# A change to a kernel

A Trainium2 kernel in raw Bass. Each change is traced through the code before it is run; then its result is given, and at the end why.

## The inputs

From the reference program:

~~~python
kernel_name = 'mk_conv_preact_d4_conv_nchw128_r2_4c5b57'
~~~

The reference program's inputs, by name, type and shape:

~~~text
x: float32 [16, 64, 32, 32]
L0_conv_W_in: float32 [128, 64]
L0_conv_conv_w: float32 [64, 1, 4]
L0_conv_conv_b: float32 [64]
L0_conv_W_xproj: float32 [8, 64]
L0_conv_W_dt: float32 [64, 4]
L0_conv_b_dt: float32 [64]
L0_conv_A_log: float32 [64, 2]
L0_conv_D_param: float32 [64]
L0_conv_W_out: float32 [64, 64]
L0_conv_ln_g: float32 [64]
L0_conv_ln_b: float32 [64]
L1_conv_gamma: float32 [64]
L1_conv_beta: float32 [64]
L1_conv_w_lbp: float32 [64, 64, 3, 3]
L1_conv_w_1x1: float32 [64, 64, 1, 1]
L1_conv_b_1x1: float32 [64]
L2_conv_w1: float32 [32, 64]
L2_conv_b1: float32 [32]
L2_conv_a1: float32 []
L2_conv_w2: float32 [32, 64]
L2_conv_b2: float32 [32]
L2_conv_a2: float32 []
L2_conv_wa: float32 [64, 64]
L2_conv_ba: float32 [64]
L2_conv_aa: float32 []
L3_conv_theta_s: float32 [64, 2]
L3_conv_w_dw: float32 [64]
L3_conv_w_pw: float32 [64, 64]
~~~

## The kernel

This version passes the check below. Parts that the changes do not touch are left out, as marked.

~~~python
import numpy as np
import concourse.bass as bass
from concourse import mybir
from concourse.alu_op_type import AluOpType as ALU
from contextlib import ExitStack
F32 = mybir.dt.float32
F32R = mybir.dt.float32r
BF16 = mybir.dt.bfloat16
ACT = mybir.ActivationFunctionType
AX = mybir.AxisListType
P = 128
IMAGES, C, HH, WW = 16, 64, 32, 32
L = HH * WW
HALF = L // 2
PAIRS = IMAGES // 2
# ... lines 16 to 22 left out
MATS = (["e12", "batch", "mean64", "wout"] + ["bc%d" % n for n in range(2 * STATE)]
        + ["w11", "wpw", "wa", "ba", "ident"])
# ... lines 25 to 44 left out
    def link(self, ins):
        self.k += 1
        ins.then_inc(self.sem, 1)
        self.eng.wait_ge(self.sem, self.base + self.k)
# ... lines 49 to 55 left out
def need(eng, sem, value):
    if not (isinstance(value, int) and value <= 0):
        eng.wait_ge(sem, value)
# ... lines 59 to 62 left out
def build(nc, x, pack, out):
    with ExitStack() as ctx:
        def sb(name, shape, dt=F32):
            return ctx.enter_context(nc.sbuf_tensor(name, shape, dt))
        X = sb("X", [P, PAIRS, L])
        W = sb("W", [P, NPACK])
        RA = sb("RA", [P, PAIRS, L])
# ... lines 70 to 78 left out
        IB = sb("IB", [P, P], BF16)
        PS = ctx.enter_context(nc.psum_tensor("PS", [P, 8, HALF], F32))
        def mat(name, w=P):
            return W[:, OFF[name]:OFF[name] + w]
        def col(name, n=P):
            return W[0:n, OFF[name]:OFF[name] + 1]
        def bank(n):
            return PS[:, n, :]
        def two(n):
            return PS[:, n:n + 2, :].rearrange("p a b -> p (a b)")
        def pair(t, p):
            if isinstance(p, int):
                return t[:, p, :]
            return t[:, bass.ds(p, 1), :].rearrange("p a n -> p (a n)")
        def half(t, p, h):
            if isinstance(p, int):
                return t[:, p, h * HALF:(h + 1) * HALF]
            return t[:, bass.ds(p, 1), h * HALF:(h + 1) * HALF].rearrange("p a n -> p (a n)")
# ... lines 97 to 133 left out
        XS = RA
# ... lines 135 to 142 left out
        tE = temp(0)
        tU = temp(1)
        tM = temp(2)
# ... lines 146 to 171 left out
              for t in (RB[:, 8 * L:10 * L], RB[:, 10 * L:12 * L], EX)]
        V = [v.rearrange("p (c m) -> p c m", c=CHUNKS)
             for v in (RA[:, 4, :], RB[:, 12 * L:13 * L], RB[:, 13 * L:14 * L])]
        GB = [RB[:, 14 * L:15 * L], RA[:, 5, :], RA[:, 6, :]]
        OT = [RA[:, 7, 0:HALF], RA[:, 7, HALF:L]]
        EQ, EF = [[RA[:, i, h * HALF:(h + 1) * HALF] for h in range(2)] for i in (0, 2)]
        ZEARLY = [R[:, i * L:(i + 1) * L] for i in (5, 6)]
        ZLATE = [WS[:, i, :] for i in range(2)]
        def parts_of(q):
            return ZEARLY if isinstance(q, int) and q < 2 else ZLATE
        def product(p, h):
            return bank(7 if isinstance(p, int) and (p, h) == (PAIRS - 1, 1) else 5)
        SLOTS1 = 9
        FILLS = {5: (3, 7), 6: (0, 12), 7: (0, 13)}
        def fills_at(p, slot):
            first, count = FILLS[p]
            start = sum(c for q, (_, c) in FILLS.items() if q < p)
            return [start + j for j in range(count) if first + j * (SLOTS1 - first) // count == slot]
        STEPS = [(0, 0), (1, 0), (0, 1), (1, 1)] + [(j, par) for j in range(2, CHUNKS) for par in range(2)]
        LAST = [2, 3] + list(range(5, 2 * CHUNKS, 2))
        NMOVES = 12
        CG = 16
        D = RB[:, 0:PAIRS * L].rearrange("p (c g) -> p c g", c=C)
        AM = [[RB[:, PAIRS * L + (2 * n + a) * CG * P:PAIRS * L + (2 * n + a + 1) * CG * P]
               .rearrange("p (c m) -> p c m", c=CG) for a in range(2)] for n in range(2)]
        D1 = [EX[:, i * HALF:(i + 1) * HALF] for i in range(2)]
        HAT = [EX[:, i * HALF:(i + 1) * HALF].rearrange("p (c y) -> p c y", c=CG) for i in range(4)]
        HATV = W[:, OFF["e12"]:OFF["e12"] + HALF].rearrange("p (c y) -> p c y", c=CG)
        HATP = W[:, OFF["bc0"]:OFF["bc0"] + HALF].rearrange("p (c y) -> p c y", c=CG)
        E = RA.rearrange("p b n -> p (b n)").rearrange("p (x g c) -> p x g c", g=4, c=C)
        S3 = RB[:, 0:PAIRS * L].rearrange("p (b n) -> p b n", b=PAIRS)
        IN_A, IN_B, IN_C, IN_D, GN1, BN1, GN2A, GN2B, GN3A, GN3B = range(10)
# ... lines 204 to 210 stand in the diff
            s_mm s_read m_ready
            mrow_mm m_copied t_mm p_ready pv_done first_added add_done add_dve sum_mm ln_sum rec_done acc_read x2_done
            g3_dve g3_act hat_done hat_pool am_zero am_dve am_act tr_mm tr_act tr_dve s1_mm s1_copied s2_mm s2_copied
            bk_mm bk_act bk_dve pw_mm res_done stored""".split()
        s = {n: ctx.enter_context(nc.semaphore(n)) for n in names}
        x_in = [ctx.enter_context(nc.semaphore("x_in%d" % p)) for p in range(PAIRS)]
        block = ctx.enter_context(nc.Block())
        xd = x.rearrange("(p two) c h w -> (two c) p (h w)", two=2)
        od = out.rearrange("(p two) c h w -> (two c) p (h w)", two=2)
        def transposed_out(copy, n):
            q, xb = divmod(n, 8)
            src = bank(2 + n % 4).rearrange("p (x a c) -> p x a c", x=4, a=2)
            dst = D.rearrange("p c (q a x) -> p q x a c", q=2, a=2)[:, q, 4 * xb:4 * xb + 4]
            for a in range(2):
                last = copy(dst[:, :, a], src[:, :, a])
            return last
        def back_out(copy, n):
            q, xb = divmod(n, 8)
            src = bank(n % 4).rearrange("p (x b y) -> p x b y", x=4, b=4)
            dst = S3[:, 4 * q:4 * q + 4, :].rearrange("p b (y x) -> p x b y", x=WW)[:, 4 * xb:4 * xb + 4]
            return copy(dst, src)
        @block.sync
        def _(sp):
            for p in range(PAIRS):
                sp.dma_start(X[:, p, :], xd[:, p, :]).then_inc(x_in[p], 16)
                if p == 0:
                    sp.dma_start(W[:, NLATE:NPACK], pack[:, NLATE:NPACK]).then_inc(s["packed_early"], 16)
            sp.dma_start(W[:, 0:NLATE], pack[:, 0:NLATE]).then_inc(s["packed"], 16)
            taps9 = pack[:, NPACK:NPACK + 9 * P].rearrange("p (t m) -> p t m", t=9)
            low_a, low_b = taps9[OF_A, :, 0:C], taps9[OF_B, :, C:P]
            sp.dma_start(WC[OF_A, 0:3], low_a[:, 0:3]).then_inc(s["wc_in"], 16)
            sp.dma_start(WC[OF_B, 0:3], low_b[:, 3:6]).then_inc(s["wc_in"], 16)
# ... lines 243 to 254 left out
            def stacked(q, b):
                need(sp, s["t_mm"], 32 * q - 64)
                if isinstance(q, int) and q == 2:
# ... lines 258 to 260 left out
                for src, places in ((zh, ((0, 32), (0, 64))), (zl, ((64,), (32,)))):
                    if src is zl:
# ... lines 263 to 292 left out
            for h in range(2):
                sp.wait_ge(s["res_done"], 2 * PAIRS - 1 + h)
                sp.dma_start(half(od, PAIRS - 1, h), half(X, PAIRS - 1, h)).then_inc(s["stored"], 16)
            sp.wait_ge(s["stored"], 16 * (PAIRS + 1))
        @block.vector
        def _(v):
            ch = Chain(v, s["dve_step"])
            link = ch.link
            def coefs_stat(lo=0, hi=PAIRS):
# ... lines 302 to 305 left out
                link(v.tensor_tensor(SQ[:, lo:hi], mean, mean, ALU.mult))
                v.tensor_tensor(var, var, SQ[:, lo:hi], ALU.add).then_inc(s["stat_ready"], 1)
            def coefs_var(nth, lo=0, hi=PAIRS):
                v.wait_ge(s["group_mm"], nth + 1)
                both = PS[:, 7, 0:2 * (hi - lo)].rearrange("p (a b) -> p a b", b=2)
                link(v.tensor_copy(GS[:, lo:hi, 0], both[:, :, 0]))
                link(v.tensor_tensor(SQ[:, lo:hi], both[:, :, 0], GS[:, lo:hi, 0], ALU.mult))
                v.scalar_tensor_tensor(VAR[:, lo:hi], both[:, :, 1], EPS, SQ[:, lo:hi], ALU.add, ALU.subtract)\
                    .then_inc(s["var_ready"], 1)
            def coefs_shift(nth, lo=0, hi=PAIRS):
# ... lines 316 to 319 left out
                v.scalar_tensor_tensor(SH[:, lo:hi], GS[:, lo:hi, 0], -1.0, SC[:, lo:hi], ALU.mult, ALU.mult)\
# ... lines 321 to 326 left out
            def stats(p, h):
                if isinstance(p, int):
                    return v.bn_stats(BST[:, p, h, :], half(X, p, h))
                return v.bn_stats(BST[:, bass.ds(p, 1), h, :].rearrange("p a k -> p (a k)"), half(X, p, h))
# ... lines 331 to 341 left out
            def taps(p, b):
                v.wait_ge(s["tap_done"], p + 1)
                xp = two(2 * b)
                for j in (1, 2, 3):
                    i = v.scalar_tensor_tensor(AC[b][:, j:L], xp[:, 0:L - j], col("cw%d" % (3 - j)),
                                               AC[b][:, j:L], ALU.mult, ALU.add)
# ... lines 348 to 370 left out
            taps(2, 0)
            coefs_var(IN_D, 6, PAIRS)
            taps(3, 1)
            coefs_shift(IN_D, 6, PAIRS)
            taps(4, 0)
            v.wait_ge(s["exp_a"], 1)
            link(v.tensor_scalar(ANEG, AEXP, -1.0, None, ALU.mult))
            taps(5, 1)
            v.wait_ge(s["wdt_mm"], 1)
            v.tensor_copy(WDT[:, :], PS[:, 6, 0:P]).then_inc(s["setup_done"], 1)
            taps(6, 0)
            taps(7, 1)
            v.wait_ge(s["packed"], 16)
            link(v.tensor_copy(IB[:, :], mat("ident")))
            for par in range(2):
                q = slice(par * C, (par + 1) * C)
                o = slice(OFF["wout"] + par * C, OFF["wout"] + (par + 1) * C)
                link(v.tensor_reduce(MEANO[q], W[q, o], AX.X, ALU.add))
                link(v.tensor_scalar(MEANO[q], MEANO[q], 1.0 / C, None, ALU.mult))
                i = v.tensor_scalar(W[q, o], W[q, o], MEANO[q], None, ALU.subtract)
                if par:
                    i.then_inc(s["wout_done"], 1)
                else:
                    link(i)
            v.wait_ge(s["prelu_in"], 6 * 16)
            link(v.tensor_scalar(OMA, A12, -1.0, 1.0, ALU.mult, ALU.add))
            link(v.tensor_tensor(AB, A12, B12, ALU.mult))
            link(v.tensor_scalar(mat("wpw"), mat("wpw"), col("wdw"), None, ALU.mult))
            def soft(p, h):
                n = 2 * p + h
                v.wait_ge(s["u_done"], n + 1)
                v.scalar_tensor_tensor(tE[h], bank(0), -1.0, tE[h], ALU.add, ALU.subtract)\
# ... lines 403 to 409 stand in the diff
            def scan(p, h):
                n = 2 * p + h
                v.wait_ge(s["b_read"], n + 1)
                v.wait_ge(s["da_done"], n + 1)
                for j in range(STATE):
                    first = 0.0 if h == 0 else tB[0][j][:, HALF - 1:HALF]
                    i = v.tensor_tensor_scan(tB[h][j], tA[h][j], bank(1 + j), first, ALU.mult, ALU.add)
                i.then_inc(s["scan_done"], 1)
            def outputs(p, h):
                n = 2 * p + h
                v.wait_ge(s["scan_done"], n + 1)
                v.wait_ge(s["c_mm"], n + 1)
                v.tensor_tensor(tAB[h], PS[:, 3:5, :], tBB[h], ALU.mult).then_inc(s["c_read"], 1)
            def skip(p, h):
                n = 2 * p + h
                v.wait_ge(s["c_read"], n + 1)
                v.scalar_tensor_tensor(tA[h][0], half(XS, p, h), col("dpar"), tA[h][0], ALU.mult, ALU.add)\
                    .then_inc(s["hc_done"], 1)
            def norm(p, h):
                n = 2 * p + h
                v.wait_ge(s["r_done"], n + 1)
                v.tensor_tensor(product(p, h), product(p, h), tR[h], ALU.mult).then_inc(s["normed0"], 1)
            def residual0(p, h):
                n = 2 * p + h
                v.wait_ge(s["normed0"], n + 1)
                v.scalar_tensor_tensor(half(X, p, h), product(p, h), col("lng"), half(X, p, h), ALU.mult, ALU.add)\
                    .then_inc(s["blk0_done"], 1)
            def output_last():
                v.wait_ge(s["hc_done"], 2 * PAIRS)
                v.wait_ge(s["o_mm"], 2 * PAIRS - 2)
                link(v.tensor_tensor(tY[1], tA[1][0], tA[1][1], ALU.add))
                v.tensor_tensor(tY[1], tY[1], half(ZS, PAIRS - 1, 1), ALU.mult).then_inc(s["y_last"], 1)
            def turn(p, h, lead=True, lag=True, tail=False):
                inputs(p, h)
                scan(p, h)
                outputs(p, h)
                skip(p, h)
                if tail:
                    output_last()
                if lead:
                    soft(p + 1, h)
                if lag:
                    norm(*before(p, h))
# ... lines 453 to 460 stand in the diff
                turn(p, 1)
            turn(PAIRS - 1, 0, lead=False)
            turn(PAIRS - 1, 1, lead=False, tail=True)
            norm(PAIRS - 1, 1)
            residual0(PAIRS - 1, 1)
            v.wait_ge(s["sums_done"], 2 * PAIRS)
            v.tensor_tensor(MV, XSUM[:, :, 0, :], XSUM[:, :, 1, :], ALU.add).then_inc(s["stat_ready"], 1)
            coefs_var(GN1)
            coefs_shift(GN1)
            b0, b1 = BM[:, 0, :], BM[:, 1, :]
            link(v.tensor_tensor(MV, MV, SC.unsqueeze(2).to_broadcast([P, PAIRS, 2]), ALU.mult))
            v.tensor_tensor(b1, MV[:, :, 1], SC, ALU.mult)
            link(v.tensor_tensor(b0, MV[:, :, 0], SH, ALU.add))
            link(v.tensor_tensor(SQ, b0, MV[:, :, 0], ALU.add))
            link(v.tensor_tensor(SQ, SQ, SH, ALU.mult))
            link(v.tensor_tensor(b1, b1, SQ, ALU.add))
            v.tensor_reduce(BS, BM, AX.X, ALU.add).then_inc(s["stat_ready"], 1)
            v.wait_ge(s["group_mm"], BN1 + 1)
            mean, msq = PS[:, 7, 0:1], PS[:, 7, 1:2]
            link(v.tensor_copy(BT[:, 0:1], mean))
            link(v.tensor_tensor(BT[:, 2:3], mean, BT[:, 0:1], ALU.mult))
            v.scalar_tensor_tensor(BT[:, 3:4], msq, EPS, BT[:, 2:3], ALU.add, ALU.subtract)\
                .then_inc(s["var_ready"], 1)
            link(v.tensor_scalar(SHG, SH, BT[:, 0:1], col("gamma"), ALU.subtract, ALU.mult))
            v.wait_ge(s["root_done"], BN1 + 1 - GN1)
            v.tensor_scalar(SB, SC, BT[:, 4:5], col("gamma"), ALU.mult, ALU.mult)
            v.tensor_scalar(TB, SHG, BT[:, 4:5], col("beta"), ALU.mult, ALU.add).then_inc(s["coef_ready"], 1)
            v.wait_ge(s["coef_ready"], BN1 + 1)
            def relu(p, b, h):
                v.wait_ge(s["moved_odd" if p % 2 else "moved_even"], 64 * (p // 2) + 64)
                q = slice(h * HALF, (h + 1) * HALF)
                v.wait_ge(s["conv_mm"], 2 * p + h + 1)
                v.scalar_tensor_tensor(YF[b][:, q], bank(h), 0.0, GF[b][:, q], ALU.max, ALU.add)\
                    .then_inc(s["y1_done"], 1)
            def add_half(p, h, first=4):
                v.wait_ge(s["w1_mm"], 2 * p + h + 1)
                v.scalar_tensor_tensor(half(X, p, h), bank(first + h), col("b11"), half(X, p, h),
# ... lines 498 to 505 left out
            def operands(q, h):
# ... lines 507 to 509 left out
                v.scalar_tensor_tensor(EF[h], bank(6 + h), OMA, EQ[h], ALU.mult, ALU.add).then_inc(s["zf_done"], 1)
            def biased(q, c):
                v.wait_ge(s["asm_mm"], 2 * q + c + 1)
                ba = mat("ba").unsqueeze(1).to_broadcast([P, CHUNKS // 2, P])
# ... lines 514 to 517 left out
            def negative(q, b, c):
                v.wait_ge(s["asm_done"], 2 * q + c + 1)
                v.tensor_scalar(v_chunks(b, c), bank(6 + c), 0.0, col("aa"), ALU.min, ALU.mult)\
# ... lines 521 to 539 left out
            def scaled(p, h):
                v.wait_ge(s["acc_read"], 2 * p + h + 1)
                v.wait_ge(s["rec_done"], 2 * p + h + 1)
                link(v.tensor_tensor(bank(6 + h), bank(6 + h), OT[h], ALU.mult))
            def residual(p, h):
                v.tensor_tensor(half(X, p, h), bank(6 + h), half(X, p, h), ALU.add).then_inc(s["x2_done"], 1)
# ... lines 546 to 551 left out
            def attend(p, b, lead=True, lag=True, v0=9, extra={}):
                for n in range(2 * CHUNKS):
# ... lines 554 to 573 left out
                    if lag:
# ... lines 575 to 582 left out
            v.tensor_scalar(inner(UB[0])[OF_B], X[OF_B, 0, :].rearrange("p (y x) -> p y x", y=HH),
                            SB[OF_B, 0:1], TB[OF_B, 0:1], ALU.mult, ALU.add).then_inc(s["ub_first"], 1)
# ... lines 585 to 625 left out
            attend(0, 0, lag=False, v0=7, extra={1: lambda: add_half(7, 0, 0), 2: lambda: add_half(7, 1, 0),
# ... lines 627 to 632 left out
            grid = mat("grid", WW).unsqueeze(1).to_broadcast([P, CG, WW])
            def hat(g, a):
                w = HAT[2 * min(g, 1) + a]
                tv = mat(("thy", "thx")[a], C)[:, g * CG:(g + 1) * CG].unsqueeze(2).to_broadcast([P, CG, WW])
                link(v.tensor_tensor(HATV, grid, tv, ALU.add))
                link(v.tensor_scalar(w, HATV, -1.0, 1.0, ALU.mult, ALU.add))
# ... lines 639 to 650 left out
            def normed3(p):
                v.tensor_scalar(G3[:, p, :], X[:, p, :], SC[:, p:p + 1], SH[:, p:p + 1], ALU.mult, ALU.add)\
# ... lines 653 to 701 left out
                if n in (0, 1):
                    place(1, (2 * n, 2 * n + 1))
                if n in (2, 7):
                    hat(2 + n // 7, 1)
                if n in (5, 6, 9, 10):
                    at = 2 * (n % 4 - 1)
                    place(1 + n // 4, (at, at + 1))
            for n in range(1, 16, 2):
                v.wait_ge(s["bk_mm"], n + 1)
                back_out(v.tensor_copy, n).then_inc(s["bk_dve"], 1)
            with v.Fori(0, PAIRS // 2) as k:
                for j in range(4):
                    v.wait_ge(s["pw_mm"], 4 * k + j + 1)
                    v.tensor_tensor(half(X, 2 * k + j // 2, j % 2), bank(4 + j),
                                    half(X, 2 * k + j // 2, j % 2), ALU.add).then_inc(s["res_done"], 1)
        @block.scalar
        def _(a):
            act = a.activation
            ch = Chain(a, s["act_step"])
            link = ch.link
            a.wait_ge(s["packed_early"], 16)
            act(AEXP, W[:, OFF["al0"]:OFF["al0"] + STATE], ACT.Exp).then_inc(s["exp_a"], 1)
            a.preload_act_table_set("silu_and_others")
            def first(p, b):
                a.wait_ge(s["xz_mm"], 2 * p + 1)
                need(a, s["silux_done"], p - 1)
                act(AC[b], two(2 * b), ACT.Identity, bias=col("cb"), scale=col("cw3")).then_inc(s["tap_done"], 1)
                a.wait_ge(s["xz_mm"], 2 * p + 2)
                act(pair(ZS, p), two(4), ACT.Silu).then_inc(s["siluz_done"], 1)
            def second(p, b):
                a.wait_ge(s["taps_done"], p + 1)
                act(pair(XS, p), AC[b], ACT.Silu).then_inc(s["silux_done"], 1)
# ... lines 734 to 743 stand in the diff
                a.wait_ge(s["dta_read"], n + 1)
                act(tE[h], tE[h], ACT.Exp, scale=-1.0).then_inc(s["e_done"], 1)
                a.wait_ge(s["e_done"], n + 1)
                need(a, s["nd_done"], n)
                need(a, s["ln_done"], n)
                act(bank(0), tE[h], ACT.Identity, bias=ONE).then_inc(s["u_done"], 1)
            first(0, 0)
            first(1, 1)
            second(0, 0)
            with a.Fori(1, PAIRS // 2) as k:
                first(2 * k, 0)
                second(2 * k - 1, 1)
                first(2 * k + 1, 1)
                second(2 * k, 0)
            a.wait_ge(s["silux_done"], PAIRS - 1)
            soft_parts(0, 0)
            second(PAIRS - 1, 1)
            a.preload_act_table_set("natural_log_exp_and_others")
            a.wait_ge(s["setup_done"], 1)
            def soft_log(p, h):
                n = 2 * p + h
                a.wait_ge(s["nd_done"], n + 1)
                need(a, s["b_read"], n - 1)
# ... lines 767 to 773 stand in the diff
                i.then_inc(s["da_done"], 1)
            def square(p, h):
                n = 2 * p + h
                a.wait_ge(s["o_mm"], n + 1)
                need(a, s["v_mm"], n - 1)
                act(tQ[h], product(p, h), ACT.Square).then_inc(s["sq_done"], 1)
            def inverse_sd(p, h):
                n = 2 * p + h
                a.wait_ge(s["v_mm"], n + 1)
                need(a, s["blk0_done"], n - 1)
                link(act(tR[h], bank(6), ACT.Ln, bias=EPSC))
                act(tR[h], tR[h], ACT.Exp, scale=-0.5).then_inc(s["r_done"], 1)
            def root(nth, lo=0, hi=PAIRS):
                a.wait_ge(s["var_ready"], nth + 1)
                src, dst = (BT[:, 3:4], BT[:, 4:5]) if nth == BN1 else (VAR[:, lo:hi], SC[:, lo:hi])
                link(act(dst, src, ACT.Ln))
                act(dst, dst, ACT.Exp, scale=-0.5).then_inc(s["root_done"], 1)
            def sums0(p, h):
                a.wait_ge(s["blk0_done"], 2 * p + h + 1)
                for k, (dead, func) in enumerate(((XS, ACT.Copy), (ZS, ACT.Square))):
                    if isinstance(p, int):
                        total = XSUM[:, p, h, k:k + 1]
                    else:
                        total = XSUM[:, bass.ds(p, 1), h, k:k + 1].rearrange("p a k -> p (a k)")
                    i = act(half(dead, p, h), half(X, p, h), func, scale=(1.0 / L, 1.0 / 32)[k], accum_out=total)
                i.then_inc(s["sums_done"], 1)
            def turn(p, h, lead=True, lag=True):
                if lag:
                    square(*before(p, h))
                if lead:
                    soft_parts(p + 1, h)
                    soft(p + 1, h)
                if lag:
                    inverse_sd(*before(p, h))
                if lead or h == 0:
                    grow(*after(p, h))
                if lead:
                    soft_log(p + 1, h)
                if not isinstance(p, int) or p > 0:
                    sums0(p - 1, h)
            soft(0, 0)
# ... lines 815 to 822 stand in the diff
            turn(1, 1)
            with a.Fori(2, PAIRS - 1) as p:
                ch.enter(p - 2, 2)
                turn(p, 0)
                turn(p, 1)
                ch.leave(PAIRS - 3)
            turn(PAIRS - 1, 0, lead=False)
            turn(PAIRS - 1, 1, lead=False)
            square(PAIRS - 1, 1)
            inverse_sd(PAIRS - 1, 1)
            sums0(PAIRS - 1, 0)
            sums0(PAIRS - 1, 1)
            root(GN1)
            root(BN1)
            def shifts(p):
                b = p % 2
                rows = slice(PW, PW * PW)
                to = slice(0, (PW - 1) * PW)
                for u, done, src, dst in ((UA, "ua_done", OF_A, OF_B), (UB, "ub_done", OF_B, OF_A)):
                    flat = u[b].rearrange("p a c -> p (a c)")
                    a.wait_ge(s[done], p + 1 if done == "ua_done" else p)
                    a.dma_start(flat[dst, to], flat[src, rows])\
                        .then_inc(s["shifted_odd" if b else "shifted_even"], 16)
            def natural(p, u, of, done):
                need(a, s["conv_mm"], 2 * p - 2)
                act(inner(u[p % 2])[of], X[of, p, :].rearrange("p (y x) -> p y x", y=HH), ACT.Identity,
                    scale=SB[of, p:p + 1], bias=TB[of, p:p + 1]).then_inc(s[done], 1)
            a.wait_ge(s["edges_done"], 3)
            a.wait_ge(s["coef_ready"], BN1 + 1)
            natural(0, UA, OF_A, "ua_done")
            for p in range(1, 6):
                natural(p, UA, OF_A, "ua_done")
                natural(p, UB, OF_B, "ub_done")
# ... lines 856 to 872 left out
            def probs(p, n):
                j, par = STEPS[n]
                slot = PT[j % SLOTS][par]
                if par == 0:
# ... lines 877 to 879 left out
                    elif isinstance(p, int) and p == PAIRS - 1 and j >= SLOTS + 2:
# ... lines 881 to 886 left out
            def max_rows(q, b, par):
                for h in range(2):
                    a.wait_ge(s["mrow_mm"], 4 * q + 2 * par + h + 1)
                    act(stack(b, par, 0)[96:98, h * HALF:(h + 1) * HALF], PS[96:98, 6 + h, :],
                        ACT.Copy).then_inc(s["m_copied"], 1)
            def product_out(p, h):
                a.wait_ge(s["pv_done"], 2 * CHUNKS * p + 2 * CHUNKS - 1 + h)
                if isinstance(p, int) and p == PAIRS - 1:
# ... lines 895 to 902 left out
            def attend(p, b, lead=True, lag=True, extra={}):
                for n in range(2 * CHUNKS):
# ... lines 905 to 913 left out
                    if n == 3:
                        if lag:
# ... lines 916 to 918 left out
                    if n == 4:
                        if lead:
                            relu_part(p + 2, 1)
                        if lag:
# ... lines 923 to 926 left out
                    if n in (6, 7) and lag:
# ... lines 928 to 939 left out
            attend(0, 0, lag=False, extra={15: lambda: root(GN2B, 3, PAIRS)})
# ... lines 941 to 990 left out
        def _(g):
# ... lines 992 to 997 left out
            def normal(p):
                need(g, s["xz_mm"], 2 * p - 2)
                g.tensor_scalar(G[p % 2], X[:, p, :], SC[:, p:p + 1], SH[:, p:p + 1], ALU.mult, ALU.add)\
                    .then_inc(s["g_ready"], 1)
            def add_bias(p):
                g.wait_ge(s["g_ready"], p + 1)
                g.tensor_scalar(X[:, p, :], X[:, p, :], 1.0, col("lnb"), ALU.mult, ALU.add).then_inc(s["xb_done"], 1)
            power(IN_A, 0, 1)
            g.wait_ge(s["coef_ready"], IN_A + 1)
            normal(0)
            power(IN_B, 1, 3)
            g.wait_ge(s["coef_ready"], IN_B + 1)
            normal(1)
            add_bias(0)
            normal(2)
            power(IN_C, 3, 6)
            add_bias(1)
            g.wait_ge(s["coef_ready"], IN_C + 1)
            normal(3)
            add_bias(2)
            normal(4)
            power(IN_D, 6, PAIRS)
            add_bias(3)
            normal(5)
            add_bias(4)
            g.wait_ge(s["coef_ready"], IN_D + 1)
            normal(6)
            add_bias(5)
            normal(7)
            add_bias(6)
            add_bias(7)
            def soft(p, h):
                n = 2 * p + h
                g.wait_ge(s["ln_done"], n + 1)
# ... lines 1032 to 1038 stand in the diff
                g.wait_ge(s["hc_done"], n + 1)
                need(g, s["o_mm"], n - 1)
                link(g.tensor_tensor(tY[h], tA[h][0], tA[h][1], ALU.add))
# ... lines 1042 to 1048 stand in the diff
            output(0, 1)
            soft(1, 1)
            output(1, 0)
            with g.Fori(2, PAIRS) as p:
                ch.enter(p - 2, 4)
                soft(p, 0)
                output(p - 1, 1)
                soft(p, 1)
                output(p, 0)
                ch.leave(PAIRS - 2)
            g.wait_ge(s["sums_done"], 10)
            for edge in (PLANES[:, :, 0, :], PLANES[:, :, PW - 1, :], PLANES[:, :, 1:PW - 1, 0:PW:PW - 1]):
                g.memset(edge, 0.0).then_inc(s["edges_done"], 1)
            g.wait_ge(s["coef_ready"], BN1 + 1)
            def g1(p):
                need(g, s["moved_odd" if p % 2 else "moved_even"], 64 * (p // 2))
                g.tensor_scalar(GI[p % 2], X[:, p, :], SC[:, p:p + 1], SH[:, p:p + 1], ALU.mult, ALU.add)\
                    .then_inc(s["g1_ready"], 1)
            for p in range(5):
                g1(p)
            def normed(q):
                need(g, s["asm_mm"], 2 * q - 4)
                m = min(q, PAIRS - 1)
                g.tensor_scalar(GB[q % 3], X[:, m, :], SC[:, m:m + 1], SH[:, m:m + 1], ALU.mult, ALU.add)\
                    .then_inc(s["gb_ready"], 1)
            def low_z(q):
                for h in range(2):
                    g.wait_ge(s["hi_done"], 2 * q + h + 1)
                    if h == 0:
                        need(g, s["stack_in"], 16 * NMOVES * q)
                    cols = slice(h * HALF, (h + 1) * HALF)
                    zh, zl = parts_of(q)
                    g.tensor_tensor(zl[:, cols], EF[h], zh[:, cols], ALU.subtract).then_inc(s["lo_done"], 1)
# ... lines 1082 to 1129 left out
            grid = mat("grid", WW).unsqueeze(1).to_broadcast([P, CG, WW])
# ... lines 1131 to 1135 left out
            for gr in (2, 3):
                tv = mat("thy", C)[:, gr * CG:(gr + 1) * CG].unsqueeze(2).to_broadcast([P, CG, WW])
                g.wait_ge(s["am_act"], 4 * gr)
                link(g.tensor_tensor(HATP, grid, tv, ALU.add))
                link(g.tensor_scalar(HAT[2], HATP, 0.0, 1.0, ALU.min, ALU.mult))
                link(g.tensor_scalar(HATP, HATP, 0.0, 1.0, ALU.max, ALU.mult))
                g.tensor_tensor(HAT[2], HAT[2], HATP, ALU.subtract).then_inc(s["hat_pool"], 1)
                g.wait_ge(s["hat_pool"], gr - 1)
        @block.tensor
        def _(t):
            mm = t.matmul
            def group(nth, lo=0, hi=PAIRS):
                t.wait_ge(s["stat_ready"], nth + 1)
                if nth == BN1:
                    i = mm(PS[:, 7, 0:2], mat("batch"), BS)
                else:
                    i = mm(PS[:, 7, 0:2 * (hi - lo)], mat("pairs"), MV[:, lo:hi].rearrange("p a b -> p (a b)"))
                i.then_inc(s["group_mm"], 1)
            def project_x(p):
# ... lines 1155 to 1157 left out
                for h in range(2):
                    i = mm(bank(2 * b + h), mat("winx"), G[b][:, h * HALF:(h + 1) * HALF])
                i.then_inc(s["xz_mm"], 1)
            def project_z(p):
                b = p % 2
                need(t, s["siluz_done"], p)
                for h in range(2):
                    i = mm(bank(4 + h), mat("winz"), G[b][:, h * HALF:(h + 1) * HALF])
# ... lines 1166 to 1182 left out
            mm(PS[:, 6, 0:P], W[0:2 * RANK, OFF["dtl"]:OFF["dtl"] + P],
# ... lines 1184 to 1187 left out
            t.wait_ge(s["setup_done"], 1)
            t.wait_ge(s["silux_done"], 1)
            def dt(p, h):
                n = 2 * p + h
                need(t, s["dt_read"], n)
                mm(bank(7), WDT[:, :], half(XS, p, h)).then_inc(s["dt_mm"], 1)
            def states(p, h, o):
                n = 2 * p + h
                need(t, s["c_read" if o else "scan_done"], n)
                for j in range(STATE):
                    i = mm(bank(1 + 2 * o + j), mat("bc%d" % (2 * o + j)), half(XS, p, h))
                i.then_inc(s["c_mm" if o else "b_mm"], 1)
            def project_out(p, h):
                n = 2 * p + h
                if isinstance(p, int) and (p, h) == (PAIRS - 1, 1):
                    t.wait_ge(s["y_last"], 1)
                    t.wait_ge(s["dt_read"], 2 * PAIRS)
                else:
                    t.wait_ge(s["y_done"], n + 1)
                    need(t, s["blk0_done"], n)
                mm(product(p, h), mat("wout"), tY[h]).then_inc(s["o_mm"], 1)
            def variance(p, h):
                n = 2 * p + h
                t.wait_ge(s["sq_done"], n + 1)
                need(t, s["r_done"], n)
                mm(bank(6), mat("mean64"), tQ[h]).then_inc(s["v_mm"], 1)
            def turn(p, h, lead=True, lag=True):
                if lead:
                    dt(p + 1, h)
                if lag:
                    project_out(*before(p, h))
                    variance(*before(p, h))
# ... lines 1220 to 1233 stand in the diff
                turn(p, 0)
# ... lines 1235 to 1254 stand in the diff
                return PS[h * C:(h + 1) * C, k, :].rearrange("p (y x) -> p y x", y=BAND)
            def rows01(p, k, dx):
                u = (UA, UB)[k][p % 2]
                for h in range(2):
                    y = slice(h * BAND, (h + 1) * BAND)
                    i = mm(conv_out(k, h), WC[:, 3 * k + dx, :], u[:, y, dx:dx + WW],
                           start=(k == 0 and dx == 0), stop=(k == 1 and dx == 2))
                return i
            def rows2(p, dx):
                for k, (u, of) in enumerate(((UA, OF_A), (UB, OF_B))):
                    for h in range(2):
                        y = h * BAND + 2
                        i = mm(conv_out(k, h), WC[of, 6 + dx, :], u[p % 2][of, y:y + BAND, dx:dx + WW],
                               start=(k == 1 and dx == 0), stop=(k == 0 and dx == 2))
                return i
            def first_pair(tap):
                for k, (u, of) in enumerate(((UA, OF_A), (UB, OF_B))):
                    dy, dx = divmod(tap, 3)
                    at = tap if dy == 2 else 3 * ((dy + k) % 2) + dx
                    for h in range(2):
                        y = h * BAND + dy
                        i = mm(conv_out(k, h), WC[of, at, :], u[0][of, y:y + BAND, dx:dx + WW],
                               start=(tap == 0), stop=(tap == 8))
                    if tap == 8:
                        i.then_inc(s["conv_mm"], 1)
            def pointwise(p, b, first=4):
                t.wait_ge(s["y1_done"], 2 * p + 2)
                need(t, s["x1_done"], 2 * p)
                for h, rows in enumerate((OF_A, OF_B)):
                    for k in range(2):
                        i = mm(PS[k * C:(k + 1) * C, first + h, :], mat("w11")[rows, h * C:(h + 1) * C],
                               YF[b][rows, k * HALF:(k + 1) * HALF])
# ... lines 1287 to 1304 left out
            def operands_free(q):
                t.wait_ge(s["gb_ready"], q + 1)
                if isinstance(q, int) and q < 2:
# ... lines 1308 to 1310 left out
            def operands(q, b):
                for par, rows in enumerate((OF_A, OF_B)):
                    for h in range(2):
                        i = mm(PS[h * C:(h + 1) * C, 6 + par, :], WE[rows, :], GB[b][rows, h * HALF:(h + 1) * HALF])
                    i.then_inc(s["z_mm"], 1)
            def values(q, b, h):
                if isinstance(q, int) and q < 2:
# ... lines 1318 to 1320 left out
                for c in range(CHUNKS // 2):
                    at = h * HALF + c * P
                    i = mm(PS[:, 6 + h, c * P:(c + 1) * P], GB[b][:, at:at + P], mat("wa"))
                i.then_inc(s["asm_mm"], 1)
            def rows(q, b, n, h):
# ... lines 1326 to 1329 left out
                mm(bank(2 + h), stack(b, par, 0)[0:96, tile * P:(tile + 1) * P],
                   stack(b, par, 1)[0:96, h * HALF:(h + 1) * HALF]).then_inc(s["s_mm"], 1)
            def max_rows(q, par):
# ... lines 1333 to 1335 left out
                for h in range(2):
                    if par:
                        t.wait_ge(s["m_copied"], 4 * q + h + 1)
                    for c in range(4):
                        i = mm(PS[96:98, 6 + h, c * P:(c + 1) * P], MB[:, par, 4 * h + c, :], IB[:, :])
                    i.then_inc(s["mrow_mm"], 1)
            def scores(p, b, n):
# ... lines 1343 to 1345 left out
                for h in range(2):
                    need(t, s["p_ready"], 32 * p + 2 * n + h - 1)
                    mm(bank(4 + h), stack(b, par, 1)[0:98, j * P:(j + 1) * P],
                       stack(b, par, 0)[0:98, h * HALF:(h + 1) * HALF]).then_inc(s["t_mm"], 1)
            def products(p, b, j, h):
                if h == 0:
                    t.wait_ge(s["p_ready"], 32 * p + 2 * LAST[j] + 2)
                if j == 0:
                    if isinstance(p, int) and p == 0:
# ... lines 1355 to 1357 left out
                for par in range(2):
                    i = mm(PS[par * C:(par + 1) * C, h, :], V[b][:, j, par * C:(par + 1) * C],
# ... lines 1360 to 1362 left out
            def sums(p, b, h):
                if h == 0 and not (isinstance(p, int) and p == PAIRS - 1):
                    t.wait_ge(s["add_done"], 6 * p + 6)
                if isinstance(p, int) and p == PAIRS - 1:
                    t.wait_ge(s["add_dve"], 6)
                    t.wait_ge(s["x2_done"], 2 * p)
                elif isinstance(p, int) and p == PAIRS - 2:
# ... lines 1370 to 1373 left out
                for par in range(2):
                    i = mm(PS[par * C:(par + 1) * C, 6 + h, :], mat("ones", C),
# ... lines 1376 to 1379 left out
            def attend(p, b, lead=True, lag=True, first=False):
                for n in range(2 * CHUNKS):
# ... lines 1382 to 1393 left out
                    elif lag:
# ... lines 1395 to 1400 left out
                    if n in (5, 6) and lag:
# ... lines 1402 to 1428 left out
            attend(0, 0, lag=False, first=True)
# ... lines 1430 to 1440 left out
            for n in range(16):
# ... lines 1442 to 1454 left out
                for c in range(4):
                    xx = 4 * xb + c
                    src = G3[:, 4 * q:4 * q + 4, :].rearrange("p b (y x) -> p x (b y)", x=WW)[:, xx]
                    i = t.transpose(PS[:, 2 + n % 4, c * P:(c + 1) * P], src, mat("ident"))
                i.then_inc(s["tr_mm"], 1)
            def shift_y(n):
# ... lines 1461 to 1464 left out
                for c in range(4):
                    ch = 4 * n + c
                    i = mm(PS[:, n % 2, c * P:(c + 1) * P], D[:, ch, :], AM[ch // CG % 2][0][:, ch % CG, :])
                i.then_inc(s["s1_mm"], 1)
            def shift_x(n):
# ... lines 1470 to 1473 left out
                for c in range(4):
                    ch = 4 * n + c
                    i = mm(PS[:, 2 + n % 2, c * P:(c + 1) * P], D1[n % 2][:, c * P:(c + 1) * P],
# ... lines 1477 to 1487 left out
            for n in range(16):
# ... lines 1489 to 1491 left out
                for c in range(4):
                    xx = 4 * xb + c
                    src = E[:, xx, 2 * q:2 * q + 2, :].rearrange("p a c -> p (a c)")
                    i = t.transpose(PS[:, n % 4, c * P:(c + 1) * P], src, mat("ident"))
# ... lines 1496 to 1498 left out
            for j in range(4):
                mm(bank(4 + j), mat("wpw"), half(S3, j // 2, j % 2)).then_inc(s["pw_mm"], 1)
            with t.Fori(1, PAIRS // 2) as k:
                for j in range(4):
                    t.wait_ge(s["res_done"], 4 * k + j - 3)
                    mm(bank(4 + j), mat("wpw"), half(S3, 2 * k + j // 2, j % 2)).then_inc(s["pw_mm"], 1)
def _packed(w):
    pack = np.zeros((P, NPACK + 9 * P), np.float32)
    def both(name, m):
        for par in range(2):
            o = (name if isinstance(name, int) else OFF[name]) + par * C
# ... lines 1510 to 1548 left out
    pack[:, OFF["ident"]:OFF["ident"] + P] = np.eye(P)
# ... lines 1550 to 1552 left out
def kernel(**inputs):
    import concourse.bacc as bacc
    from concourse.bass_utils import run_bass_kernel_spmd
    w = {k: np.asarray(v) for k, v in inputs.items()}
# ... lines 1557 to 1562 left out
~~~

## The check

Each version is built for the chip and then run in the instruction-level simulator with its race detector on. The run must end, and the outputs must be finite and agree with the reference within bounds. A version can fail by a data race, a semaphore race, a deadlock, NaN or inf, wrong values, a read of memory that it has not written, or a refusal by the build. The simulator fills memory that was never written with NaN and refuses most reads of bytes that still belong to an earlier tile. The race detector takes semaphore waits and drains, with what follows from them, as order. Queue order serves between TensorE's matmuls and transposes, except in the row-tile case below; on another engine it does not order a compute instruction's write after an earlier compute instruction's read, whatever the distance. It also counts as data races, when nothing orders them, two engines on one PSUM bank and 32-partition quadrant, reads included; two matmuls from different row tiles of one tiling mode into one bank and quadrant; and two Pool instructions in which different Q7 cores both read or both write the same 16 partitions, the cores being counted from each operand's start partition. A wait on an engine's compute instruction covers its earlier compute instructions. Most reads of SBUF or PSUM bytes last written under another tensor's name are refused, padding included.

## Change 1, to the kernel above

~~~diff
--- before.py
+++ after.py
@@ -204,7 +204,7 @@
         names = """packed_early packed wc_in prelu_in edges_done exp_a wdt_mm wout_done setup_done dve_step act_step pool_step
             stat_ready group_mm var_ready pow_done root_done coef_ready
             g_ready xb_done xz_mm tap_done taps_done silux_done siluz_done
-            dt_mm b_mm c_mm o_mm v_mm e_done dta_read u_done dt_read nd_done ln_done dt_done dtx_done
+            dt_mm b_mm c_mm o_mm v_mm e_done dta_read u_done dt_read nd_done ln_done dt_first dtx_first dt_done dtx_done
             b_read da_done scan_done c_read hc_done y_done y_last sq_done r_done normed0 blk0_done sums_done
             g1_ready ua_done ub_first ub_done shifted_even shifted_odd moved_even moved_odd conv_mm y1_done w1_mm x1_done
             minus_done gb_ready z_mm z_read zf_done hi_done lo_done stack_in asm_mm asm_done v_part v_done
@@ -403,7 +403,10 @@
                     .then_inc(s["nd_done"], 1)
             def inputs(p, h):
                 n = 2 * p + h
-                v.wait_ge(s["dtx_done"], n + 1)
+                if isinstance(p, int) and n == 0:
+                    v.wait_ge(s["dtx_first"], 1)
+                else:
+                    v.wait_ge(s["dtx_done"], n)
                 v.wait_ge(s["b_mm"], n + 1)
                 both = tU[h].unsqueeze(1).to_broadcast([P, STATE, HALF])
                 v.tensor_tensor(PS[:, 1:3, :], PS[:, 1:3, :], both, ALU.mult).then_inc(s["b_read"], 1)
@@ -453,8 +456,19 @@
                     residual0(*before(p, h))
             v.wait_ge(s["xb_done"], PAIRS)
             soft(0, 0)
+            v.wait_ge(s["ln_done"], 1)
+            v.wait_ge(s["dt_read"], 1)
+            link(v.tensor_tensor(tM[0], tM[0], tU[0], ALU.add))
+            v.tensor_tensor(tM[0], tM[0], tE[0], ALU.subtract).then_inc(s["dt_first"], 1)
+            v.wait_ge(s["dt_first"], 1)
+            v.wait_ge(s["silux_done"], PAIRS)
+            v.tensor_tensor(tU[0], tM[0], half(XS, 0, 0), ALU.mult).then_inc(s["dtx_first"], 1)
+            inputs(0, 0)
             soft(0, 1)
-            turn(0, 0, lag=False)
+            scan(0, 0)
+            outputs(0, 0)
+            skip(0, 0)
+            soft(1, 0)
             turn(0, 1)
             with v.Fori(1, PAIRS - 1) as p:
                 turn(p, 0)
@@ -734,10 +748,14 @@
             def soft_parts(p, h):
                 n = 2 * p + h
                 a.wait_ge(s["dt_mm"], n + 1)
-                need(a, s["dt_done"], n - 1)
+                if isinstance(p, int) and n == 2:
+                    a.wait_ge(s["dt_first"], 1)
+                need(a, s["dt_done"], n - 2)
                 act(tE[h], bank(7), ACT.Abs, bias=col("bdt")).then_inc(s["dta_read"], 1)
                 need(a, s["da_done"], n - 1)
-                need(a, s["dtx_done"], n - 1)
+                if isinstance(p, int) and n == 2:
+                    a.wait_ge(s["dtx_first"], 1)
+                need(a, s["dtx_done"], n - 2)
                 act(tM[h], bank(7), ACT.Relu, bias=col("bdt")).then_inc(s["dt_read"], 1)
             def soft(p, h):
                 n = 2 * p + h
@@ -767,7 +785,10 @@
                 act(tU[h], bank(0), ACT.Ln).then_inc(s["ln_done"], 1)
             def grow(p, h):
                 n = 2 * p + h
-                a.wait_ge(s["dt_done"], n + 1)
+                if isinstance(p, int) and n == 0:
+                    a.wait_ge(s["dt_first"], 1)
+                else:
+                    a.wait_ge(s["dt_done"], n)
                 need(a, s["y_done"], n - 1)
                 for j in range(STATE):
                     i = act(tA[h][j], tM[h], ACT.Exp, scale=ANEG[:, j:j + 1])
@@ -815,8 +836,8 @@
             soft_log(0, 0)
             soft_parts(0, 1)
             soft(0, 1)
+            grow(0, 0)
             soft_log(0, 1)
-            grow(0, 0)
             turn(0, 0, lag=False)
             turn(0, 1)
             turn(1, 0)
@@ -1032,7 +1053,7 @@
                 g.wait_ge(s["dt_read"], n + 1)
                 link(g.tensor_tensor(tM[h], tM[h], tU[h], ALU.add))
                 g.tensor_tensor(tM[h], tM[h], tE[h], ALU.subtract).then_inc(s["dt_done"], 1)
-                g.wait_ge(s["dt_done"], n + 1)
+                g.wait_ge(s["dt_done"], n)
                 g.tensor_tensor(tU[h], tM[h], half(XS, p, h), ALU.mult).then_inc(s["dtx_done"], 1)
             def output(p, h):
                 n = 2 * p + h
@@ -1042,7 +1063,6 @@
                 g.tensor_tensor(tY[h], tY[h], half(ZS, p, h), ALU.mult).then_inc(s["y_done"], 1)
             g.wait_ge(s["silux_done"], PAIRS)
             g.wait_ge(s["siluz_done"], PAIRS)
-            soft(0, 0)
             soft(0, 1)
             output(0, 0)
             soft(1, 0)
@@ -1220,14 +1240,22 @@
                 if lead or h == 0:
                     states(*after(p, h), 0)
                     states(*after(p, h), 1)
+            def idle(n, b, ident=None):
+                w = IB[:, :] if ident is None else ident
+                for k in range(n):
+                    mm(PS[:, b, (k % 4) * P:(k % 4 + 1) * P], w, w)
             dt(0, 0)
+            idle(13, 6, mat("ident"))
             t.wait_ge(s["taps_done"], PAIRS)
             t.wait_ge(s["siluz_done"], PAIRS)
             states(0, 0, 0)
             dt(0, 1)
             states(0, 0, 1)
             t.wait_ge(s["silux_done"], PAIRS)
-            turn(0, 0, lag=False)
+            dt(1, 0)
+            idle(11, 6, mat("ident"))
+            states(0, 1, 0)
+            states(0, 1, 1)
             t.wait_ge(s["wout_done"], 1)
             turn(0, 1)
             with t.Fori(1, PAIRS - 1) as p:
@@ -1235,20 +1263,17 @@
                 turn(p, 1)
             turn(PAIRS - 1, 0, lead=False)
             turn(PAIRS - 1, 1, lead=False)
-            def idle(n):
-                for k in range(n):
-                    mm(PS[:, 0, (k % 4) * P:(k % 4 + 1) * P], IB[:, :], IB[:, :])
             t.wait_ge(s["nd_done"], 2 * PAIRS)
             t.wait_ge(s["ln_done"], 2 * PAIRS)
-            idle(32)
+            idle(32, 0)
             project_out(PAIRS - 1, 1)
-            idle(8)
+            idle(8, 0)
             variance(PAIRS - 1, 1)
-            idle(72)
+            idle(72, 0)
             group(GN1)
-            idle(28)
+            idle(28, 0)
             group(BN1)
-            idle(32)
+            idle(32, 0)
             t.wait_ge(s["coef_ready"], BN1 + 1)
             BAND = HH // 2
             def conv_out(k, h):
~~~

### Trace

1. Hunks in order.
- Names: adds semaphores `dt_first`, `dtx_first`.
- DVE `inputs`: turn n=0 waits `dtx_first` 1; other turns wait `dtx_done` n instead of n+1. Banks 1-2, `tU`.
- DVE start: steps for n=0 on `tM[0]`, `tU[0]`, `tE[0]`, `XS`; `inputs(0, 0)` moves before `soft(0, 1)`; `turn(0, 0)` is unrolled.
- ACT `soft_parts`: waits become n-2, plus the `_first` waits at n=2.
- ACT `grow`: `dt_first` at n=0, else `dt_done` n.
- ACT order: `grow(0, 0)` before `soft_log(0, 1)`.
- Pool `soft`: waits `dt_done` n. Pool start: `soft(0, 0)` removed.
- PE: `idle` takes a bank and an operand; 13 and 11 idle matmuls go to bank 6; `turn(0, 0, lag=False)` is unrolled.
- PE: late idles name bank 0, as before.

2. Renumbering. Pool now runs `soft` for n=1..15. Each adds one to `dt_done` and `dtx_done`, so turn n leaves n. Pool's own wait `g.wait_ge(s["dt_done"], n)` fits: 1 at n=1, 4 at the loop's first trip, 15 at the last. DVE `inputs` waits 1 at n=1, 8 at n=8, 15 at n=15; all are reached. `grow(7, 1)` waits `dt_done` 15, which is reached. `soft_parts` at n=3 needs turn n=1 finished: n-2 = 1. At n=15 it asks 13. At n=2 it asks 0, which `need` skips, and `dt_first`/`dtx_first` stand in. The counts agree.

3. DVE steps for n=0. `soft(0, 0)` writes `tE[0]` and raises `nd_done` to 1. `v.wait_ge(s["ln_done"], 1)` is met by ACT `soft_log(0, 0)`, which itself waited `nd_done` 1. This orders DVE's own `tE[0]` write before its later read, and `tU[0]` from Ln too. `v.wait_ge(s["dt_read"], 1)` covers the Relu into `tM[0]`. The add is closed by `link`, which waits on `dve_step`, before the subtract. The subtract raises `dt_first`, which is waited. `silux_done` 8 is waited before `half(XS, 0, 0)` is read. The product into `tU[0]` overwrites a tile last read by the linked add. `inputs(0, 0)` waits `dtx_first`, so the same-engine read after write that the Trainium skill warns about for the Vector engine has its semaphore. Operands are the same full-partition temporaries the Pool used, legal for DVE. The extra `link` lies outside any loop, so it only shifts the static count.

4. Does ACT overwrite `tE[0]` or `tM[0]` too early at n=2? `soft_parts(1, 0)` waits `dt_first` 1 before Abs into `tE[0]`, after the subtract read it. Before Relu into `tM[0]` it has `need(a, s["da_done"], n - 1)` = 1, covering `grow(0, 0)`'s reads, and `dtx_first` 1, covering DVE's product. `soft_log(1, 0)` writes `tU[0]` after `b_read` 1, that is, after `inputs(0, 0)` read it. Closed.

5. Is the earlier `grow(0, 0)` safe where `tA` might share bytes with the convolution buffers? Formerly `dt_done` came from Pool after it waited `silux_done` 8; `dt_first` comes before DVE's `silux_done` wait, so that order is gone. ACT's `second(PAIRS - 1, 1)` is the last reader of `AC`. But `soft(0, 0)` follows it on ACT and contains `a.wait_ge(s["e_done"], n + 1)`; a wait on an engine's compute instruction covers its earlier compute instructions, so `second` is finished. Readers of `G` on PE are covered by ACT's `xz_mm` waits, DVE's `taps` by `taps_done`, and Pool's `add_bias` by DVE's `xb_done` wait before `nd_done`. Where `tA` lies is left out, but these edges cover those earlier users.

6. Deadlock walk of the start. ACT: `soft_parts(0, 0)`, `second(7)`, `soft(0, 0)` (u=1), `soft_log(0, 0)` after nd=1 (ln=1), `soft_parts(0, 1)` with `dt_mm` 2, `soft(0, 1)` with nd 1 and ln 1 (u=2), `grow(0, 0)` after `dt_first` (da=1), `soft_log(0, 1)` after nd=2. DVE: `soft(0, 0)`, the n=0 steps, `inputs(0, 0)` after b_mm=1, `soft(0, 1)` after u=2 (nd=2), `scan` after da=1, `outputs` after c_mm=1, `skip` (hc=1), `soft(1, 0)` after u=3.
ACT gives u=3 from `soft_parts(1, 0)`: `dt_mm` 3 needs PE `dt(1, 0)`, which needs `dt_read` 2, already raised. Nothing there waits on DVE's `soft(1, 0)`.

7. Continuing: ACT `grow(0, 1)` waits `dt_done` 1; Pool `soft(0, 1)` gives it from ln=2 and `dt_read` 2. Then `soft_log(1, 0)` needs nd=3 and b_read=1. DVE `turn(0, 1)` needs dtx=1, `b_mm` 2 (PE `states(0, 1, 0)` after scan_done 1) and da=2. Pool `output(0, 0)` follows hc=1 and gives `y_done` 1; PE `project_out(0, 0)` gives `o_mm` 1 for ACT `square(0, 0)`. PE's unrolled text has the same calls as `turn(0, 0, lag=False)`: `dt(1, 0)`, `states(0, 1, 0)`, `states(0, 1, 1)`. No cycle.

8. Idle matmuls, bank 6. Its earlier user is the WDT product, which DVE copied before `setup_done`; PE waits `setup_done` 1 before `dt(0, 0)`. ACT's `first` reads banks 0-5 and `soft_parts` bank 7. The next reader is `inverse_sd`, after `variance(0, 0)` on the same PE queue. The second batch also precedes that. DVE works in banks 0-4 then. So no two engines meet in bank 6; overlapping columns are TensorE queue order.

9. Is `ident` loaded at the first idle? DVE waits `packed` only after `taps(7, 1)`, and PE reaches `idle(13, 6, mat("ident"))` before `taps_done` 8. PE's `packed` wait is not printed. However `states(0, 0, 0)` reads `bc0`. In `MATS` it stands between `wout` and `ident`, both of which DVE reads only after `packed`. The only waits between the idle and that read are `taps_done` and `siluz_done`; the first covers DVE only through `taps(7, 1)`, before its `packed` wait, and ACT's printed lines up to there wait only `packed_early`. So the passing kernel's order for `bc0` must be set before `dt(0, 0)`, in lines 1166-1187 or through Pool's `g_ready`; it covers the same DMA's `ident`. `ident` is not rewritten by DVE's weight edits (`wout`, `wpw`).

10. `IB` as default operand is only used late, as before; every printed `idle` call now names its bank. Two more semaphores leave the total well below the Trainium skill's 256. `sums0` overwriting `XS` for pair 0 waits `blk0_done`, a later DVE instruction, so DVE's new read of `XS` is covered.

11. Weighing. No printed access loses its order. The riskiest new access is the idle's early read of `ident`, closed by the order that `states(0, 0, 0)` already needs for `bc0`; next is the early `grow(0, 0)`, closed by ACT's `e_done` wait. The arithmetic is the same operations on a different engine. The forecast is a pass, with a small remainder for the unprinted `packed` wait.

Verdict before the run: it passes the check (chance of passing: 88 in 100).

### Result

The version passed the check. It also gave the right result on a Trainium2 chip.

## Why change 1 passed

A near version read memory that it had not written, or went out of bounds:

~~~text
RuntimeError: Attempt to read data for sbuf tensor IB (id: 18) accessed memory that's uninitialized
~~~

From that version to this one:

~~~diff
--- before.py
+++ after.py
@@ -1241,9 +1241,10 @@
                     states(*after(p, h), 0)
                     states(*after(p, h), 1)
-            def idle(n, b):
+            def idle(n, b, ident=None):
+                w = IB[:, :] if ident is None else ident
                 for k in range(n):
-                    mm(PS[:, b, (k % 4) * P:(k % 4 + 1) * P], IB[:, :], IB[:, :])
+                    mm(PS[:, b, (k % 4) * P:(k % 4 + 1) * P], w, w)
             dt(0, 0)
-            idle(44, 6)
+            idle(13, 6, mat("ident"))
             t.wait_ge(s["taps_done"], PAIRS)
             t.wait_ge(s["siluz_done"], PAIRS)
@@ -1253,5 +1254,5 @@
             t.wait_ge(s["silux_done"], PAIRS)
             dt(1, 0)
-            idle(36, 6)
+            idle(11, 6, mat("ident"))
             states(0, 1, 0)
             states(0, 1, 1)
~~~

The change could most easily have broken at the early idle matmuls, which read an operand before PE has waited for DVE's late setup. `IB` is written by `link(v.tensor_copy(IB[:, :], mat("ident")))`, which stands after `taps(7, 1)` and `v.wait_ge(s["packed"], 16)`. PE reaches the first idle after `t.wait_ge(s["setup_done"], 1)`, which DVE raises between `taps(5, 1)` and `taps(6, 0)`, so it does not cover that copy.

The near version's `idle(44, 6)` multiplied `IB[:, :]` there, and its message names tensor `IB` as uninitialized. The message does not name the matmul; likely it is the first of those. In this version `w = IB[:, :] if ident is None else ident` and `idle(13, 6, mat("ident"))` read `W`, which a DMA fills. PE's wait for that DMA is not printed; the run shows the bytes were there and the race detector found the order.

The late idles still use `IB`, but follow `t.wait_ge(s["wout_done"], 1)`, whose increment DVE issues after the linked copy. The deciding rule, that most reads of bytes never written fail, a matmul's operands among them, comes from the check and the message; the order comes from the code. The result states that the chip also gave the right result.

The trace in hindsight. The decisive steps are 9, which asks whether `ident` is loaded at the first idle, and 10, which keeps `IB` to late uses. Step 10 names no closing line for that; it is `t.wait_ge(s["wout_done"], 1)`.

Step 6 is false in "ACT gives u=3 from `soft_parts(1, 0)`": `u_done` is raised by `soft(1, 0)`, after `nd_done` 2 and `ln_done` 2. The walk still closes, since both come before DVE's `soft(1, 0)`.

Step 9 rested on left-out lines for the `packed` wait and inferred the layout from `MATS`; step 5 did not see where `tA` lies. The pass settles both for the simulator's order.

To carry over. When filler matmuls move earlier on the TensorE queue, check for each operand which instruction writes it and whether a wait before the new position covers that write, not only whether the output bank is free.
